# A change to a kernel

A Trainium2 kernel in raw Bass. Each change is traced through the code before it is run; then its result is given, and at the end why.

## The inputs

From the reference program:

~~~python
kernel_name = 'mk_early_fusion_d2_tok_img1024_r4_b6b0b3'
~~~

The reference program's inputs, by name, type and shape:

~~~text
x: float32 [32, 3, 96, 96]
txt: float32 [32, 32, 256]
L0_tok_ln1_g: float32 [768]
L0_tok_ln1_b: float32 [768]
L0_tok_W_proj: float32 [768, 256]
L0_tok_b_proj: float32 [256]
L0_tok_ln2_g: float32 [256]
L0_tok_ln2_b: float32 [256]
L0_tok_cls_token: float32 [1, 1, 256]
L0_tok_pos_emb: float32 [1, 37, 256]
L0_attn_w_qkv: float32 [256, 768]
L0_attn_w_proj: float32 [256, 256]
L0_attn_b_proj: float32 [256]
L0_ffn_Wr: float32 [256, 8]
L0_ffn_W1: float32 [8, 256, 1024]
L0_ffn_W2: float32 [8, 1024, 256]
L1_attn_weight: float32 [4096, 256]
L1_ffn_clip_x: float32 [1]
L1_ffn_clip_down: float32 [1]
L1_ffn_w_gate: float32 [704, 256]
L1_ffn_w_up: float32 [704, 256]
L1_ffn_w_down: float32 [256, 704]
~~~

## The kernel

This version passes the check below. Parts that the changes do not touch are left out, as marked.

~~~python
from contextlib import ExitStack
import concourse.bass as bass
from concourse import mybir
F32 = mybir.dt.float32
F32R = mybir.dt.float32r
BF16 = mybir.dt.bfloat16
I32 = mybir.dt.int32
U32 = mybir.dt.uint32
ALU = mybir.AluOpType
ACT = mybir.ActivationFunctionType
X = mybir.AxisListType.X
EPS = 1e-5
NB = 32
NPT = 36
NT = 69
D = 256
NH = 16
HD = D // NH
HP = 32
PAIRS = NB // 2
SIDE = 6
PIX = 16
ROWS = 3 * PIX
NE = 8
CAP = NB * NT // NE
# ... lines 26 to 36 left out
        def _(sp):
            for s in used:
                sp.sem_clear(s)
def tokens(nc, k, ins):
    with ExitStack() as ctx:
        sb = lambda n, s, d=F32: ctx.enter_context(nc.sbuf_tensor(n, s, d))
        used = []
        sem = lambda n: used.append(ctx.enter_context(nc.semaphore(n))) or used[-1]
        img = [sb("img_hi", [128, ROWS, 96]), sb("img_lo", [64, ROWS, 96])]
        size = [128, 64]
        xn = [sb("xn_hi", [128, SIDE, ROWS * PIX]), sb("xn_lo", [64, SIDE, ROWS * PIX])]
# ... lines 48 to 56 left out
        st = [sb(f"tok_st{g}", [size[g], SIDE, 2, 6]) for g in range(2)]
        mv = [sb(f"tok_mv{g}", [size[g], SIDE, 2]) for g in range(2)]
        rs = [sb(f"tok_rs{g}", [size[g], SIDE]) for g in range(2)]
        xt = [sb(f"tok_xt{i}", [128, 6, 384]) for i in range(2)]
        zt = sb("tok_zt", [128, 2, NB, NPT])
        st2 = sb("tok_st2", [NPT, NB, 6])
        mv2 = sb("tok_mv2", [NPT, NB, 2])
# ... lines 64 to 66 left out
        s_w = sem("s_tok_w")
# ... lines 68 to 72 left out
        s_st = sem("s_tok_stats")
        s_mv = sem("s_tok_meanvar")
        s_ve = sem("s_tok_vareps")
        s_rs = sem("s_tok_rstd")
# ... lines 77 to 79 left out
        s_z = sem("s_tok_z")
        s_ze = sem("s_tok_z_evacuated")
        s_zt = sem("s_tok_z_tokens")
        s_st2 = sem("s_tok_stats2")
        s_mv2 = sem("s_tok_meanvar2")
        s_ve2 = sem("s_tok_vareps2")
        s_rs2 = sem("s_tok_rstd2")
        s_zn = sem("s_tok_zn")
        zero = sb("zero", [92, 6 * D])
        s_zero = sem("s_zero")
        bk = k.bank
        block = ctx.enter_context(nc.Block())
# ... lines 92 to 242 left out
    sb = lambda n, s, d=F32: ctx.enter_context(nc.sbuf_tensor(n, s, d))
# ... lines 244 to 272 left out
        sb = lambda n, s, d=F32: ctx.enter_context(nc.sbuf_tensor(n, s, d))
        used = []
        sem = lambda n: used.append(ctx.enter_context(nc.semaphore(n))) or used[-1]
        two = lambda n, s, d=F32: [sb(f"{n}{i}", s, d) for i in range(2)]
        four = lambda n, s, d=F32: [sb(f"{n}{i}", s, d) for i in range(4)]
        H = k.H
        st = two("at_st", [NT, 2, 6])
        mv = two("at_mv", [NT, 2, 2])
        rs = two("at_rs", [NT, 2])
# ... lines 282 to 293 left out
        s_st, s_mv, s_ve, s_rs, s_hn = (sem(f"s_at_{n}") for n in ("stats", "meanvar", "vareps", "rstd", "hn"))
# ... lines 295 to 297 left out
        s_S, s_mx, s_sub, s_exp, s_sum, s_rc, s_nrm = (
            sem(f"s_at_{n}") for n in ("scores", "max", "sub", "exp", "sum", "recip", "norm"))
        s_T, s_te, s_PV, s_xa, s_xd, s_hb = (
            sem(f"s_at_{n}") for n in ("turned", "turned_sb", "pv", "out_by_act", "out_by_dve", "bias"))
# ... lines 302 to 305 left out
        LAST = PAIRS - 1
        HT, Q, K, V, PROJ, BACK = range(6)
# ... lines 308 to 343 left out
        block = ctx.enter_context(nc.Block())
# ... lines 345 to 383 left out
            def turn(i, q, u):
                n = unit(i, q, u)
                pe.wait_ge(s_nrm, n + 1)
                if not (isinstance(n, int) and n == 0):
                    pe.wait_ge(s_te, n)
                for h in range(8):
                    x = pe.transpose(tb[0:NT, h // 4, NT * (h % 4):NT * (h % 4) + NT],
                                     eb[u][:, NT * h:NT * h + NT], k.ident[0:NT, 0:NT])
                x.then_inc(s_T, 1)
# ... lines 393 to 467 left out
            def turned(i, q, u):
                act.wait_ge(s_T, unit(i, q, u) + 1)
                copy(ets[u % 2][:].rearrange("p (c t) -> p c t", c=2), tb[0:NT, :, 0:CW]).then_inc(s_te, 1)
# ... lines 471 to 620 left out
def route(nc, k, ins):
    G = 4
    with ExitStack() as ctx:
        sb = lambda n, s, d=F32: ctx.enter_context(nc.sbuf_tensor(n, s, d))
        used = []
        sem = lambda n: used.append(ctx.enter_context(nc.semaphore(n))) or used[-1]
        two = lambda n, s, d=F32: [sb(f"{n}{i}", s, d) for i in range(2)]
# ... lines 628 to 632 left out
        st = two("rt_st", [NT, G, 6])
        mv = two("rt_mv", [NT, G, 2])
        rs = two("rt_rs", [NT, G])
        xm = two("rt_x", [NT, G, D])
        xT = two("rt_xT", [128, 2, G * NT])
# ... lines 638 to 640 left out
        ix = sb("rt_expert", [NT, G])
# ... lines 642 to 648 left out
        sl = two("rt_slot", [NT, G], U32)
        se = sb("rt_sum", [NT, G])
        s_w, s_c, s_st, s_ve, s_rs, s_x = (sem(f"s_rt_{n}") for n in ("w", "const", "stats", "vareps", "rstd", "x"))
        s_T, s_xT, s_lg, s_ch, s_dl, s_e = (
            sem(f"s_rt_{n}") for n in ("turned", "xT", "logits", "step", "less", "exp"))
        s_oh, s_rk, s_sl = (sem(f"s_rt_{n}") for n in ("onehot", "rank", "slot"))
        s_sc = [sem(f"s_rt_scattered{i}") for i in range(2)]
# ... lines 656 to 665 stand in the diff
                sp.wait_ge(s_sc[q], 16 * G * GN // 2)
        @block.tensor
        def _(pe):
            def group(i, q):
                n = i * 2 + q
                pe.wait_ge(s_x, n + 1)
                if not (isinstance(i, int) and i == 0 and q == 0):
                    pe.wait_ge(s_xT, n)
# ... lines 674 to 679 left out
                for j in range(G):
                    for c in range(2):
                        x = pe.matmul(bk[2 + q][0:NT, NE * j:NE * j + NE], xT[q][:, c, NT * j:NT * j + NT],
# ... lines 683 to 685 left out
                o = bk[4 + q][0:NT, 0:G * NE]
                pe.matmul(o, tri[:], oh[q][:].rearrange("p g e -> p (g e)"), start=True, stop=False)
                pe.matmul(o, ones[:], seen[q][:].rearrange("p g e -> p (g e)"), start=False,
                          stop=True).then_inc(s_rk, 1)
# ... lines 690 to 698 stand in the diff
                n = i * 2 + q
                act.wait_ge(s_T, n + 1)
                act.activation(xT[q][:], k.ps[:, 0:2, 0:G * NT], ACT.Copy).then_inc(s_xT, 1)
                act.wait_ge(s_dl, n + 1)
# ... lines 703 to 711 stand in the diff
                pool.wait_ge(s_ve, i * 2 + (q + 1))
                pool.tensor_tensor(rs[q][:], rs[q][:], k.mhalf[0:NT, 0:G], ALU.pow).then_inc(s_rs, 1)
            def scatter(i, q):
                pool.wait_ge(s_sl, i * 2 + (q + 1))
                pool.sem_inc(k.s_hold, 1)
                for j in range(G):
# ... lines 718 to 723 stand in the diff
            pool.wait_ge(s_c, 2)
# ... lines 725 to 743 left out
        def _(dve):
# ... lines 745 to 765 left out
                def step(x):
                    n[0] += 1
                    x.then_inc(s_ch, 1)
                    dve.wait_ge(s_ch, i * (2 * STEPS) + (q * STEPS + n[0]))
# ... lines 770 to 824 left out
            ln_stats(0, 1)
# ... lines 826 to 831 stand in the diff
    clear(nc, used)
def expert_weights(sp, k, ins, e, q):
    pick = lambda n: ins[n][bass.ds(e, 1), :, :].rearrange("a r c -> (a r) c")
    sp.dma_start(k.w1[q][:], pick("L0_ffn_W1").rearrange("(c p) f -> p c f", p=128)).then_inc(k.s_w1[q], 16)
    sp.dma_start(k.w2[q][:], pick("L0_ffn_W2").rearrange("(f p) d -> p f d", p=128)).then_inc(k.s_w2[q], 16)
def experts(nc, k, ins):
    R, J = 92, 3
    NF = FF // 128
    with ExitStack() as ctx:
        sb = lambda n, s, d=F32: ctx.enter_context(nc.sbuf_tensor(n, s, d))
        sem = lambda n: ctx.enter_context(nc.semaphore(n))
        two = lambda n, s, d=F32: [sb(f"{n}{i}", s, d) for i in range(2)]
        xe = two("ex_x", [R, J, D])
        xT = two("ex_xT", [128, 2, CAP])
# ... lines 846 to 852 left out
        s_T, s_xT, s_h, s_y, s_yT, s_B, s_ye = (
            sem(f"s_ex_{n}") for n in ("turned", "xT", "hidden", "y", "yT", "back", "y_sb"))
        s_hs = [sem("s_ex_h_by_act"), sem("s_ex_h_by_dve")]
        s_out = [sem(f"s_ex_out{i}") for i in range(2)]
        bk = k.bank
        LAST = NE // 2 - 1
# ... lines 859 to 861 left out
        block = ctx.enter_context(nc.Block())
        @block.gpsimd
        def _(pool):
            tied_weights(nc, k, ins, pool, wst, s_win, s_whi, s_wlo)
        @block.sync
        def _(sp):
            def load(i, q):
                if not (isinstance(i, int) and i == 0):
                    sp.wait_ge(s_T, i * 2 + (q - 1))
                sp.dma_start(xe[q][:], pick(xd, i * 2 + q)).then_inc(s_xe[q], 16)
            def weights(i, q):
# ... lines 873 to 890 left out
            def turn(i, q):
                n = i * 2 + q
                pe.wait_ge(s_xe[q], i * 16 + 16)
                if not (isinstance(i, int) and i == 0 and q == 0):
                    pe.wait_ge(s_xT, n)
                for c in range(2):
                    for j in range(J):
                        x = pe.transpose(bk[c][:, R * j:R * j + R], xe[q][:, j, 128 * c:128 * c + 128],
                                         k.ident[0:R, 0:R])
                x.then_inc(s_T, 1)
# ... lines 901 to 947 left out
        def _(act):
            def expert(i, q):
                n = i * 2 + q
                for f in range(0, NF, 2):
                    act.wait_ge(s_h, n * NF + f + 1)
                    act.activation(hid[q][:, f, :], bk[2][:, 0:CAP], ACT.Relu).then_inc(s_hs[0], 1)
                act.wait_ge(s_y, n + 1)
                act.activation(yT[q][:], k.ps[:, 4:6, 0:CAP], ACT.Copy).then_inc(s_yT, 1)
            with act.Fori(0, NE // 2) as i:
                expert(i, 0)
                expert(i, 1)
# ... lines 959 to 983 left out
def tied_weights(nc, k, ins, pool, wst, s_in, s_hi, s_lo):
    w = ins["L1_attn_weight"].rearrange("(h c p) e -> p h c e", c=2, p=128)
    def load(g):
        pool.dma_start(wst[g % 2][:], w[:, 4 * g:4 * g + 4]).then_inc(s_in[g % 2], 16)
    load(0)
    load(1)
    for g in range(4):
        flat = lambda t: t.rearrange("p h c e -> p (h c e)")
        hi, lo, src = flat(k.wlh[:, 4 * g:4 * g + 4]), flat(k.wll[:, 4 * g:4 * g + 4]), flat(wst[g % 2][:])
# ... lines 993 to 1000 left out
def tied_attention(nc, k, ins):
    with ExitStack() as ctx:
        sb = lambda n, s, d=F32: ctx.enter_context(nc.sbuf_tensor(n, s, d))
        used = []
        sem = lambda n: used.append(ctx.enter_context(nc.semaphore(n))) or used[-1]
        two = lambda n, s, d=F32: [sb(f"{n}{i}", s, d) for i in range(2)]
# ... lines 1007 to 1009 left out
        st = sb("ta_st", [NT, 2, 6])
        mv = sb("ta_mv", [NT, 2, 2])
        rs = sb("ta_rs", [NT, 2])
        xn = two("ta_x", [NT, 2, D])
# ... lines 1014 to 1025 left out
        s_z, s_sl, s_row, s_st, s_mv, s_ve, s_rs, s_xn = (
            sem(f"s_ta_{n}") for n in ("zeroed", "slot", "row_added", "stats", "mv", "vareps", "rstd", "x"))
        s_yg = [sem(f"s_ta_rows{p}") for p in range(2)]
        s_xh, s_xl, s_F, s_yT = (sem(f"s_ta_{n}") for n in ("xhi", "xlo", "front", "yT"))
        s_yd, s_S, s_exp, s_sum, s_rc, s_nrm, s_T, s_ah, s_al = (
            sem(f"s_ta_{n}") for n in ("ydiag", "scores", "exp", "sum", "recip", "norm", "turned", "at_hi", "at_lo"))
        s_av, s_oh, s_ol = (sem(f"s_ta_{n}") for n in ("av", "o_hi", "o_lo"))
        s_W0 = sem("s_ta_first_half_by_w")
# ... lines 1034 to 1039 stand in the diff
        wb = [k.bank[6], k.bank[7]]
        QUADS = NB // 4
        LAST = QUADS - 1
        zero = lambda n: isinstance(n, int) and n == 0
        def later(Q, u, d):
            if u + d < 8:
                return Q, u + d
            if isinstance(Q, int) and Q == LAST:
# ... lines 1048 to 1056 left out
        block = ctx.enter_context(nc.Block())
# ... lines 1058 to 1086 left out
            def turn(Q, u):
                n = unit(Q, u)
                pe.wait_ge(s_nrm, n + 1)
                if not zero(n):
                    pe.wait_ge(s_al, n)
                for h in range(8):
                    x = pe.transpose(tb[0:NT, h // 4, NT * (h % 4):NT * (h % 4) + NT],
                                     eb[u % 4][:, NT * h:NT * h + NT], k.ident[0:NT, 0:NT])
                x.then_inc(s_T, 1)
# ... lines 1096 to 1185 left out
            def turned(Q, u):
                act.wait_ge(s_T, unit(Q, u) + 1)
                copy(ah[u % 2][:].rearrange("p (c t) -> p c t", c=2), tb[0:NT, :, 0:CW]).then_inc(s_ah, 1)
# ... lines 1189 to 1223 left out
        def _(dve):
# ... lines 1225 to 1260 left out
            def turned(Q, u):
                dve.wait_ge(s_ah, unit(Q, u) + 1)
                r = lambda t: t.rearrange("p (c t) -> p c t", c=2)
                dve.tensor_tensor(r(al[u % 2][:]), tb[0:NT, :, 0:CW], r(ah[u % 2][:]),
                                  ALU.subtract).then_inc(s_al, 1)
            def values(Q, u, c):
# ... lines 1267 to 1269 left out
                dve.tensor_tensor(r(ol), vb[:, :, 0:CW].rearrange("p j (h t) -> p j h t", h=4), r(oh),
                                  ALU.subtract).then_inc(s_ol, 1)
            def add(Q, p):
# ... lines 1273 to 1278 stand in the diff
                    n1 = later(Q, u, 1)
                    if not first and u in (2, 3):
                        add(Q - 1, u - 2)
# ... lines 1282 to 1285 left out
                        ln_apply(Q + 1, (u - 3) // 2)
                    if nxt and u in (1, 3):
# ... lines 1288 to 1302 stand in the diff
                if not zero(Q):
                    pool.wait_ge(s_row, Q * 2 + (p - 1))
                    pool.sem_inc(k.s_hold, 1)
                pool.tensor_copy(sl[p][:], k.slot[:, bass.ds(Q * 4 + 2 * p, 2)]).then_inc(s_sl, 1)
                pool.wait_ge(s_sl, Q * 2 + (p + 1))
                pool.sem_inc(k.s_hold, 1)
                for j in range(2):
                    pool.indirect_dma_start(out=yg[p][j][:], out_offset=None, in_=k.yd[:],
                                            in_offset=bass.IndirectOffsetOnAxis(sl[p][:, j:j + 1], 0),
                                            bounds_check=NE * CAP - 1, oob_is_err=False).then_inc(s_yg[p], 16)
# ... lines 1313 to 1318 stand in the diff
                pool.tensor_tensor(xl[:, v, :], xn[p][:], xh[:, v, :], ALU.subtract).then_inc(s_xl, 1)
            def diagonal(Q, u):
# ... lines 1321 to 1334 left out
            def quad(Q, first, nxt):
                for u in range(8):
# ... lines 1337 to 1343 left out
                    if not first and u == 0:
                        x_low(Q, 1)
                    if nxt and u in (0, 1):
# ... lines 1347 to 1352 stand in the diff
            pool.wait_ge(s_z, 4)
            rows(0, 0)
            rows(0, 1)
            rstd(0, 0)
            rstd(0, 1)
            for u in range(3):
                diagonal(0, u)
            x_low(0, 0)
# ... lines 1361 to 1372 stand in the diff
    GT = G * NT
# ... lines 1374 to 1396 stand in the diff
        ih = sb("ml_ih", [128, 1])
# ... lines 1398 to 1533 stand in the diff
            xq = [c2.enter_context(nc.sbuf_tensor(f"ml_xq{i}", [NT, G, D], F32)) for i in range(2)]
            xb = [c2.enter_context(nc.sbuf_tensor(f"ml_xb{i}", [NT, G, D], BF16)) for i in range(2)]
# ... lines 1536 to 1543 stand in the diff
                def _(pool):
# ... lines 1545 to 1550 stand in the diff
                def _(pe):
                    def group(i, q):
                        n = i * 2 + q
                        pe.wait_ge(s_xb, n + 1)
                        if not (isinstance(i, int) and i == 0 and q == 0):
                            pe.wait_ge(s_xT, n)
# ... lines 1557 to 1583 left out
                def _(act):
                    def whole(i, q):
                        n = i * 2 + q
                        act.wait_ge(s_q2, n + 1)
                        if not (isinstance(i, int) and i == 0):
                            act.wait_ge(s_T, n - 1)
                        act.activation(xb[q][:], xq[q][:], ACT.Identity, bias=magic[0:NT, 0:1]).then_inc(s_xb, 1)
                    def group(i, q, nxt):
# ... lines 1592 to 1598 left out
                        for m in range(MI):
# ... lines 1600 to 1604 left out
                            act.activation(gt[m % 2][0:p, :], bk[2 + m % 2][0:p, 0:GT], ACT.Silu,
                                           scale=sg[0:p, m:m + 1]).then_inc(s_gt, 1)
                            if m == 2 and nxt:
                                whole(*((i, 1) if q == 0 else (i + 1, 0)))
                    act.wait_ge(s_z, 3)
# ... lines 1610 to 1612 left out
                    with act.Fori(1, GN // 2 - 1) as i:
                        group(i, 0, True)
                        group(i, 1, True)
                    group(GN // 2 - 1, 0, True)
                    group(GN // 2 - 1, 1, False)
# ... lines 1618 to 1631 stand in the diff
                            scaled(*((i, 1) if q == 0 else (i + 1, 0)))
                        for m in range(MI):
                            r = n * MI + m
                            p = PART[m]
                            dve.wait_ge(s_up, r + 1)
                            dve.wait_ge(s_gt, r + 1)
                            h = hh[0:p, m, bass.ds(i * (2 * GT) + q * GT, GT)]
                            dve.scalar_tensor_tensor(h, bk[4 + m % 2][0:p, 0:GT], su[0:p, m:m + 1],
                                                     gt[m % 2][0:p, :], ALU.mult, ALU.mult).then_inc(s_h, 1)
                            dve.wait_ge(s_h, r + 1)
                            dve.tensor_reduce(hmx[0:p, bass.ds(r, 1)], h, X, ALU.max,
                                              apply_absolute_value=True).then_inc(s_mx, 1)
# ... lines 1644 to 1659 left out
        with ExitStack() as c2:
# ... lines 1661 to 1663 left out
            magic = c2.enter_context(nc.sbuf_tensor("ml_magic2", [128, 1], F32))
            s_z, s_q1, s_q2, s_hb, s_D, s_dn, s_res = (
                sem(f"s_md_{n}") for n in ("zero", "q1", "q2", "hb", "down", "scaled", "residual"))
# ... lines 1667 to 1669 left out
                def _(sp):
                    with sp.Fori(0, GN) as g:
                        sp.wait_ge(s_res, g + 1)
                        for a, b, c in ((0, NPT, 1), (NPT, NPT + 1, 0), (NPT + 1, NT, NPT + 1)):
                            sp.dma_start(out[bass.ds(g * G, G), c:c + b - a, :].rearrange("b s d -> s b d"),
                                         k.H[a:b, bass.ds(g * G, G), :]).then_inc(s_out, 16)
                    sp.wait_ge(s_out, 48 * GN)
                @block.gpsimd
                def _(pool):
                    pool.memset(magic[:], -ROUND).then_inc(s_z, 1)
                    with pool.Fori(0, GN // 2) as i:
                        for q in range(2):
                            pool.wait_ge(s_dn, i * (2 * G) + (q * G + G))
                            h = k.samples(i * (2 * G) + q * G, G)
                            pool.tensor_tensor(h, h, dn[q][:].rearrange("p j d -> p (j d)"), ALU.add).then_inc(s_res, 1)
# ... lines 1685 to 1695 left out
                    def group(i, q, nxt):
                        if nxt:
                            scaled(*((i, 1) if q == 0 else (i + 1, 0)))
                        if not (isinstance(i, int) and i == 0):
                            dve.wait_ge(s_res, i * 2 + (q - 1))
                        for j in range(G):
                            dve.wait_ge(s_D, i * (2 * G) + (q * G + j + 1))
                            dve.tensor_tensor(dn[q][:, j, :], bk[j % 4][0:NT, 0:D], srow[:], ALU.mult).then_inc(s_dn, 1)
# ... lines 1704 to 1712 left out
                def _(act):
                    act.wait_ge(s_z, 1)
                    def whole(i, q):
                        n = i * 2 + q
                        act.wait_ge(s_q2, n + 1)
                        if not (isinstance(i, int) and i == 0):
                            act.wait_ge(s_D, i * (2 * G) + (q * G - G))
                        act.activation(hb[q][:, :, :, 0:NT].rearrange("p m j t -> p (m j) t"),
                                       hq[q][:].rearrange("p m (j t) -> p (m j) t", j=G), ACT.Identity,
                                       bias=magic[:, 0:1]).then_inc(s_hb, 1)
                    whole(0, 0)
                    whole(0, 1)
                    with act.Fori(1, GN // 2) as i:
                        whole(i, 0)
                        whole(i, 1)
                @block.tensor
                def _(pe):
                    def group(i, q):
                        pe.wait_ge(s_hb, i * 2 + (q + 1))
                        for j in range(G):
                            if not (isinstance(i, int) and i == 0 and q == 0):
                                pe.wait_ge(s_dn, i * (2 * G) + (q * G + j - G + 1))
                            for m in range(MI):
                                p = PART[m]
                                x = pe.matmul(bk[j % 4][0:NT, 0:D], hb[q][0:p, m, j, 0:NT], wdT[0:p, m, :],
                                              start=(m == 0), stop=(m == MI - 1))
                            x.then_inc(s_D, 1)
                    group(0, 0)
                    group(0, 1)
                    with pe.Fori(1, GN // 2) as i:
                        group(i, 0)
                        group(i, 1)
def build(nc, ins, out, stages):
    with ExitStack() as ctx:
        sb = lambda n, s, d=F32: ctx.enter_context(nc.sbuf_tensor(n, s, d))
        sem = lambda n: ctx.enter_context(nc.semaphore(n))
        k = Shared()
        k.ps = ctx.enter_context(nc.psum_tensor("ps", [128, 8, 512], F32))
        k.bank = [k.ps[:, b, :] for b in range(8)]
        k.H = sb("H", [NT, NB, D])
        k.sample = lambda b: k.H[:, bass.ds(b, 1), :].rearrange("p a d -> p (a d)")
        k.samples = lambda b, n: k.H[:, bass.ds(b, n), :].rearrange("p a d -> p (a d)")
        k.ident = sb("ident", [128, 128])
        k.mhalf = sb("minus_half", [128, 8])
        k.mask = sb("head_mask", [128, 8])
        k.sem = sem
        k.s_go = sem("s_constants")
        k.s_hold = sem("s_waits_held")
        constants(nc, k, sem)
        k.slot = sb("slot", [NT, NB], U32)
        k.gate = sb("gate", [NT, NB])
# ... lines 1764 to 1769 stand in the diff
        if stages > 1:
            attention(nc, k, ins)
        attn.close()
        if stages > 2:
            with ExitStack() as tied:
                k.wlh = tied.enter_context(nc.sbuf_tensor("tied_w_hi", [128, NH, 2, D], F32R))
                k.wll = tied.enter_context(nc.sbuf_tensor("tied_w_lo", [128, NH, 2, D], F32R))
# ... lines 1777 to 1810 left out
        def _(sp):
            for a, b, c in ((0, NPT, 1), (NPT, NPT + 1, 0), (NPT + 1, NT, NPT + 1)):
                sp.dma_start(out[:, c:c + b - a, :].rearrange("b s d -> s b d"), k.H[a:b, :, :]).then_inc(s_out, 16)
            sp.wait_ge(k.s_xd0, k.xd0)
            sp.wait_ge(s_out, 48)
# ... lines 1816 to 1835 left out
~~~

## The check

Each version is built for the chip and then run in the instruction-level simulator with its race detector on. The run must end, and the outputs must be finite and agree with the reference within bounds. A version can fail by a data race, a semaphore race, a deadlock, NaN or inf, wrong values, a read of memory that it has not written, or a refusal by the build. The simulator fills memory that was never written with NaN and refuses most reads of bytes that still belong to an earlier tile. The race detector takes semaphore waits and drains, with what follows from them, as order. Queue order serves between TensorE's matmuls and transposes, except in the row-tile case below; on another engine it does not order a compute instruction's write after an earlier compute instruction's read, whatever the distance. It also counts as data races, when nothing orders them, two engines on one PSUM bank and 32-partition quadrant, reads included; two matmuls from different row tiles of one tiling mode into one bank and quadrant; and two Pool instructions in which different Q7 cores both read or both write the same 16 partitions, the cores being counted from each operand's start partition. A wait on an engine's compute instruction covers its earlier compute instructions. Most reads of SBUF or PSUM bytes last written under another tensor's name are refused, padding included.

## Change 1, to the kernel above

~~~diff
--- before.py
+++ after.py
@@ -656,10 +656,12 @@
         bk = k.bank
         GN = NB // G
         STEPS = 18
+        weights = MlpWeights(nc, k, ins, ctx, sem)
         block = ctx.enter_context(nc.Block())
         @block.sync
         def _(sp):
             sp.dma_start(wr[:], ins["L0_ffn_Wr"].rearrange("(c p) e -> p c e", p=128)).then_inc(s_w, 16)
+            weights.load(sp)
             for e in range(2):
                 expert_weights(sp, k, ins, e, e)
             for q in range(2):
@@ -690,9 +692,12 @@
             pe.wait_ge(s_w, 16)
             group(0, 0)
             group(0, 1)
-            with pe.Fori(1, GN // 2) as i:
+            with pe.Fori(1, GN // 2 - 1) as i:
                 group(i, 0)
                 group(i, 1)
+            weights.turn(pe)
+            group(GN // 2 - 1, 0)
+            group(GN // 2 - 1, 1)
         @block.scalar
         def _(act):
             def group(i, q):
@@ -703,9 +708,14 @@
                 act.activation(dl[q][:], dl[q][:], ACT.Exp).then_inc(s_e, 1)
             group(0, 0)
             group(0, 1)
-            with act.Fori(1, GN // 2) as i:
+            weights.whole(act)
+            with act.Fori(1, GN // 2 - 1) as i:
                 group(i, 0)
                 group(i, 1)
+            weights.turned(act)
+            group(GN // 2 - 1, 0)
+            group(GN // 2 - 1, 1)
+            weights.sigmoid(act)
         @block.gpsimd
         def _(pool):
             def rstd(i, q):
@@ -718,6 +728,7 @@
                     pool.indirect_dma_start(out=k.xd[:], out_offset=bass.IndirectOffsetOnAxis(sl[q][:, j:j + 1], 0),
                                             in_=xm[q][:, j, :], in_offset=None, bounds_check=NE * CAP - 1,
                                             oob_is_err=False).then_inc(s_sc[q], 16)
+            weights.pads(pool)
             pool.memset(ones[:], 1.0)
             pool.memset(tri[:], 1.0).then_inc(s_c, 1)
             pool.iota(lane_i[:], pattern=[[0, G], [1, NE]], base=0, channel_multiplier=0).then_inc(s_c, 1)
@@ -826,6 +837,7 @@
             ln_apply(0, 0)
             dve.wait_ge(s_c, 5)
             groups(0, True)
+            weights.scales(dve)
             with dve.Fori(1, GN // 2 - 1) as i:
                 groups(i, True)
             groups(GN // 2 - 1, False)
@@ -1034,6 +1046,11 @@
         s_Wg = sem("s_ta_group_by_w")
         s_wT = [sem(f"s_ta_wT{e}") for e in range(2)]
         s_B, s_add = sem("s_ta_back"), sem("s_ta_added")
+        st2 = sb("ta_st2", [NT, 2, 6])
+        mv2 = sb("ta_mv2", [NT, 2, 2])
+        y2 = sb("ta_y2", [NT, 2, D])
+        s_st2, s_mv2, s_ve2, s_rs2, s_y2, s_mx, s_z2 = (
+            sem(f"s_ta_next_{n}") for n in ("stats", "mv", "vareps", "rstd", "y", "max", "zeroed"))
         sc = k.ps[:, 0:2, :]
         tb = k.ps[:, 2:4, :]
         vb = k.ps[:, 4:6, :]
@@ -1273,6 +1290,33 @@
                 dve.wait_ge(s_B, Q * 2 + (p + 1))
                 h = k.samples(Q * 4 + 2 * p, 2)
                 dve.tensor_tensor(h, h, vb[0:NT, 0, :], ALU.add).then_inc(s_add, 1)
+            def next_stats(Q, p):
+                m = Q * 2 + (p + 1)
+                dve.wait_ge(s_add, m)
+                dve.sem_inc(k.s_hold, 1)
+                for j in range(2):
+                    x = dve.bn_stats(st2[:, j, :], k.sample(Q * 4 + (2 * p + j)))
+                x.then_inc(s_st2, 1)
+                dve.wait_ge(s_st2, m)
+                dve.sem_inc(k.s_hold, 1)
+                for j in range(2):
+                    x = dve.bn_aggr(mv2[:, j, :], st2[:, j, :])
+                x.then_inc(s_mv2, 1)
+                dve.wait_ge(s_mv2, m)
+                dve.tensor_scalar(k.rs[:, bass.ds(Q * 4 + 2 * p, 2)], mv2[:, :, 1], EPS, None, ALU.add)
+                dve.tensor_copy(k.mv[:, bass.ds(Q * 4 + 2 * p, 2), :].rearrange("p a s -> p (a s)"),
+                                mv2[:].rearrange("p a s -> p (a s)")).then_inc(s_ve2, 1)
+            def next_max(Q, p):
+                m = Q * 2 + (p + 1)
+                dve.wait_ge(s_rs2, m)
+                for j in range(2):
+                    b = Q * 4 + (2 * p + j)
+                    x = dve.tensor_scalar(y2[:, j, :], k.sample(b), k.mv[:, bass.ds(b, 1), 0],
+                                          k.rs[:, bass.ds(b, 1)], ALU.subtract, ALU.mult)
+                x.then_inc(s_y2, 1)
+                dve.wait_ge(s_y2, m)
+                dve.tensor_reduce(k.amx[0:NT, bass.ds(Q * 4 + 2 * p, 2)], y2[:], X, ALU.max,
+                                  apply_absolute_value=True).then_inc(s_mx, 1)
             def quad(Q, first, nxt):
                 for u in range(8):
                     turned(Q, u)
@@ -1288,15 +1332,25 @@
                         add_rows(Q + 1, (u - 1) // 2)
                     if nxt and u in (2, 4):
                         ln_stats(Q + 1, (u - 2) // 2)
+                    if not first and u in (4, 6):
+                        next_stats(Q - 1, (u - 4) // 2)
+                    if not first and u in (5, 7):
+                        next_max(Q - 1, (u - 5) // 2)
                     values(Q, u, 1)
+            dve.memset(k.amx[:], 0.0).then_inc(s_z2, 1)
+            dve.wait_ge(s_z2, 1)
             for p in range(2):
                 add_rows(0, p)
                 ln_stats(0, p)
                 ln_apply(0, p)
             sums(0, 0)
             all_quads(dve, quad)
-            add(LAST, 0)
-            add(LAST, 1)
+            for p in range(2):
+                add(LAST, p)
+                next_stats(LAST, p)
+            next_max(LAST, 0)
+            dve.wait_ge(s_mx, 2 * LAST + 1)
+            next_max(LAST, 1)
         @block.gpsimd
         def _(pool):
             def rows(Q, p):
@@ -1313,6 +1367,10 @@
             def rstd(Q, p):
                 pool.wait_ge(s_ve, Q * 2 + (p + 1))
                 pool.tensor_tensor(rs[:], rs[:], k.mhalf[0:NT, 0:2], ALU.pow).then_inc(s_rs, 1)
+            def next_rstd(Q, p):
+                pool.wait_ge(s_ve2, Q * 2 + (p + 1))
+                v = k.rs[:, bass.ds(Q * 4 + 2 * p, 2)]
+                pool.tensor_tensor(v, v, k.mhalf[0:NT, 0:2], ALU.pow).then_inc(s_rs2, 1)
             def x_low(Q, p):
                 pool.wait_ge(s_xh, Q * 2 + (p + 1))
                 v = slice(2 * p, 2 * p + 2)
@@ -1347,6 +1405,8 @@
                         rows(Q + 1, u)
                     if nxt and u in (2, 4):
                         rstd(Q + 1, (u - 2) // 2)
+                    if not first and u in (4, 6):
+                        next_rstd(Q - 1, (u - 4) // 2)
             for p in range(2):
                 for j in range(2):
                     pool.memset(yg[p][j][:], 0.0).then_inc(s_z, 1)
@@ -1361,12 +1421,125 @@
             x_low(0, 1)
             norm(0, 0)
             all_quads(pool, quad)
+            next_rstd(LAST, 0)
+            next_rstd(LAST, 1)
     clear(nc, used)
 QMAX = 127.0
 ROUND = 1.5 * 2.0 ** 23
 FI = 704
 MI = (FI + 127) // 128
 PART = [min(128, FI - 128 * m) for m in range(MI)]
+def mlp_tables(nc, k, sb, sem):
+    k.identb = sb("ml_ident", [128, 128], BF16)
+    k.wgT = sb("ml_wgT", [128, 2, FI], BF16)
+    k.wuT = sb("ml_wuT", [128, 2, FI], BF16)
+    k.wdT = sb("ml_wdT", [128, MI, D], BF16)
+    k.sg = sb("ml_sg", [128, MI])
+    k.su = sb("ml_su", [128, MI])
+    k.srow = sb("ml_srow", [NT, D])
+    k.sig = sb("ml_sig", [128, 2])
+    k.mv = sb("ml_mv", [NT, NB, 2])
+    k.rs = sb("ml_rs", [NT, NB])
+    k.amx = sb("ml_amx", [128, NB])
+class MlpWeights:
+    def __init__(self, nc, k, ins, ctx, sem):
+        sb = lambda n, s, d=F32: ctx.enter_context(nc.sbuf_tensor(n, s, d))
+        self.k, self.ins = k, ins
+        self.wg, self.wu = sb("mw_g", [128, MI, D]), sb("mw_u", [128, MI, D])
+        self.wd = sb("mw_d", [128, 2, FI])
+        self.wgb, self.wub = sb("mw_gb", [128, MI, D], BF16), sb("mw_ub", [128, MI, D], BF16)
+        self.wdb = sb("mw_db", [128, 2, FI], BF16)
+        self.sd = sb("mw_sd", [128, 2])
+        self.inv = sb("mw_inv", [128, 2 * MI + 2])
+        self.clip = sb("mw_clip", [128, 2])
+        self.magic = sb("mw_magic", [128, 2])
+        (self.s_w, self.s_z, self.s_id, self.s_ch, self.s_inv, self.s_r, self.s_q, self.s_T, self.s_e,
+         self.s_clip) = (sem(f"s_mw_{n}") for n in ("loaded", "zero", "ident", "step", "inverse", "rounded",
+                                                    "whole", "turned", "sb", "clip"))
+    def load(self, sp):
+        sp.wait_ge(self.s_z, 2)
+        for w, n in ((self.wg, "w_gate"), (self.wu, "w_up")):
+            src = self.ins[f"L1_ffn_{n}"]
+            sp.dma_start(w[:, 0:MI - 1, :], src[0:128 * (MI - 1), :]
+                         .rearrange("(m p) d -> p m d", p=128)).then_inc(self.s_w, 16)
+            sp.dma_start(w[0:PART[-1], MI - 1, :], src[128 * (MI - 1):FI, :]).then_inc(self.s_w, 16)
+        sp.dma_start(self.wd[:], self.ins["L1_ffn_w_down"].rearrange("(c p) i -> p c i", p=128)).then_inc(self.s_w, 16)
+        for j, n in enumerate(("x", "down")):
+            sp.dma_start(self.clip[:, j:j + 1], self.ins[f"L1_ffn_clip_{n}"].rearrange("(a b) -> a b", a=1)
+                         .broadcast_to([128, 1])).then_inc(self.s_clip, 16)
+    def pads(self, pool):
+        pool.memset(self.wg[:, MI - 1, :], 1.0).then_inc(self.s_z, 1)
+        pool.memset(self.wu[:, MI - 1, :], 1.0).then_inc(self.s_z, 1)
+        pool.memset(self.magic[:, 0:1], ROUND).then_inc(self.s_z, 1)
+        pool.memset(self.magic[:, 1:2], -ROUND).then_inc(self.s_z, 1)
+        pool.tensor_copy(self.k.identb[:], self.k.ident[:]).then_inc(self.s_id, 1)
+    def scales(self, dve):
+        k = self.k
+        dve.wait_ge(self.s_w, 80)
+        for w, s in ((self.wg, k.sg), (self.wu, k.su), (self.wd, self.sd)):
+            x = dve.tensor_reduce(s[:], w[:], X, ALU.max, apply_absolute_value=True)
+        x.then_inc(self.s_ch, 1)
+        dve.wait_ge(self.s_ch, 1)
+        for s in (k.sg, k.su, self.sd):
+            x = dve.tensor_scalar(s[:], s[:], 1.0 / QMAX, None, ALU.mult)
+        x.then_inc(self.s_ch, 1)
+        dve.wait_ge(self.s_ch, 2)
+        dve.reciprocal(self.inv[:, 0:MI], k.sg[:])
+        dve.reciprocal(self.inv[:, MI:2 * MI], k.su[:])
+        dve.reciprocal(self.inv[:, 2 * MI:2 * MI + 2], self.sd[:]).then_inc(self.s_inv, 1)
+    def sigmoid(self, act):
+        act.wait_ge(self.s_clip, 32)
+        act.activation(self.k.sig[:], self.clip[:], ACT.Sigmoid)
+    def whole(self, act):
+        act.wait_ge(self.s_inv, 1)
+        act.wait_ge(self.s_z, 4)
+        for w, o, m in ((self.wg, 0, MI), (self.wu, MI, MI), (self.wd, 2 * MI, 2)):
+            for j in range(m):
+                x = act.activation(w[:, j, :], w[:, j, :], ACT.Identity, bias=self.magic[:, 0:1],
+                                   scale=self.inv[:, o + j:o + j + 1])
+            x.then_inc(self.s_r, 1)
+        act.wait_ge(self.s_r, 3)
+        for w, b in ((self.wg, self.wgb), (self.wu, self.wub), (self.wd, self.wdb)):
+            act.activation(b[:].rearrange("p m d -> p (m d)"), w[:].rearrange("p m d -> p (m d)"), ACT.Identity,
+                           bias=self.magic[:, 1:2]).then_inc(self.s_q, 1)
+    def turn(self, pe):
+        k, bkb = self.k, [b.bitcast(BF16) for b in self.k.bank]
+        pe.wait_ge(self.s_id, 1)
+        pe.wait_ge(self.s_q, 3)
+        for t, b in enumerate((self.wgb, self.wub)):
+            if t:
+                pe.wait_ge(self.s_e, t)
+            for c in range(2):
+                for m in range(MI):
+                    x = pe.transpose(bkb[6 + c][:, 128 * m:128 * m + PART[m]],
+                                     b[0:PART[m], m, 128 * c:128 * c + 128],
+                                     k.identb[0:PART[m], 0:PART[m]])
+            x.then_inc(self.s_T, 1)
+        pe.wait_ge(self.s_e, 2)
+        for m in range(MI):
+            for c in range(2):
+                o = D * (m % 4) + 128 * c
+                x = pe.transpose(bkb[6 + m // 4][0:PART[m], o:o + 128],
+                                 self.wdb[:, c, 128 * m:128 * m + PART[m]], k.identb[:])
+        x.then_inc(self.s_T, 1)
+        pe.wait_ge(self.s_e, 3)
+        for c in range(2):
+            x = pe.matmul(k.bank[6][0:NT, 128 * c:128 * c + 128], self.sd[:, c:c + 1].broadcast_to([128, NT]),
+                          k.ident[:], start=True, stop=True)
+        x.then_inc(self.s_T, 1)
+    def turned(self, act):
+        k, bkb = self.k, [b.bitcast(BF16) for b in self.k.bank]
+        for t, w in enumerate((k.wgT, k.wuT)):
+            act.wait_ge(self.s_T, t + 1)
+            for c in range(2):
+                x = act.activation(w[:, c, :], bkb[6 + c][:, 0:FI], ACT.Copy)
+            x.then_inc(self.s_e, 1)
+        act.wait_ge(self.s_T, 3)
+        act.activation(k.wdT[:, 0:4, :].rearrange("p m d -> p (m d)"), bkb[6][:, 0:4 * D], ACT.Copy)
+        act.activation(k.wdT[:, 4, :], bkb[7][:, 0:D], ACT.Copy)
+        act.activation(k.wdT[0:PART[-1], 5, :], bkb[7][0:PART[-1], D:2 * D], ACT.Copy).then_inc(self.s_e, 1)
+        act.wait_ge(self.s_T, 4)
+        act.activation(k.srow[:], k.bank[6][0:NT, 0:D], ACT.Copy)
 def mlp(nc, k, ins, out):
     G = 4
     GN = NB // G
@@ -1374,23 +1547,11 @@
     with ExitStack() as ctx:
         sb = lambda n, s, d=F32: ctx.enter_context(nc.sbuf_tensor(n, s, d))
         sem = lambda n: ctx.enter_context(nc.semaphore(n))
-        two = lambda n, s, d=F32: [sb(f"{n}{i}", s, d) for i in range(2)]
-        identb = sb("ml_ident", [128, 128], BF16)
-        wgT = sb("ml_wgT", [128, 2, FI], BF16)
-        wuT = sb("ml_wuT", [128, 2, FI], BF16)
-        wdT = sb("ml_wdT", [128, MI, D], BF16)
-        sg = sb("ml_sg", [128, MI])
-        su = sb("ml_su", [128, MI])
-        sd = sb("ml_sd", [128, 2])
-        srow = sb("ml_srow", [NT, D])
-        clip = sb("ml_clip", [128, 2])
-        sig = sb("ml_sig", [128, 2])
-        amx = sb("ml_amx", [128, NB])
+        identb, wgT, wuT, wdT, sg, su, srow, sig = k.identb, k.wgT, k.wuT, k.wdT, k.sg, k.su, k.srow, k.sig
         gmx = sb("ml_gmx", [128, 1])
         amax = sb("ml_amax", [128, 1])
         sx = sb("ml_sx", [128, 1])
         ix = sb("ml_ix", [128, 1])
-        xn = sb("ml_x", [NT, NB, D])
         hh = sb("ml_h", [128, MI, NB * NT])
         hmx = sb("ml_hmx", [128, GN * MI])
         sh = sb("ml_sh", [128, 1])
@@ -1398,136 +1559,21 @@
         bk = k.bank
         bkb = [b.bitcast(BF16) for b in bk]
         with ExitStack() as c2:
-            wg = c2.enter_context(nc.sbuf_tensor("ml_wg", [128, MI, D], F32))
-            wu = c2.enter_context(nc.sbuf_tensor("ml_wu", [128, MI, D], F32))
-            wd = c2.enter_context(nc.sbuf_tensor("ml_wd", [128, 2, FI], F32))
-            wgb = c2.enter_context(nc.sbuf_tensor("ml_wgb", [128, MI, D], BF16))
-            wub = c2.enter_context(nc.sbuf_tensor("ml_wub", [128, MI, D], BF16))
-            wdb = c2.enter_context(nc.sbuf_tensor("ml_wdb", [128, 2, FI], BF16))
-            inv = c2.enter_context(nc.sbuf_tensor("ml_inv", [128, 2 * MI + 2], F32))
-            s_w, s_z, s_id, s_ch, s_q, s_T, s_e, s_clip = (
-                sem(f"s_mw_{n}") for n in ("loaded", "zero", "ident", "step", "whole", "turned", "sb", "clip"))
-            with nc.Block() as block:
-                @block.sync
-                def _(sp):
-                    sp.wait_ge(s_z, 2)
-                    for w, n in ((wg, "w_gate"), (wu, "w_up")):
-                        src = ins[f"L1_ffn_{n}"]
-                        sp.dma_start(w[:, 0:MI - 1, :], src[0:128 * (MI - 1), :]
-                                     .rearrange("(m p) d -> p m d", p=128)).then_inc(s_w, 16)
-                        sp.dma_start(w[0:PART[-1], MI - 1, :], src[128 * (MI - 1):FI, :]).then_inc(s_w, 16)
-                    sp.dma_start(wd[:], ins["L1_ffn_w_down"].rearrange("(c p) i -> p c i", p=128)).then_inc(s_w, 16)
-                    for j, n in enumerate(("x", "down")):
-                        sp.dma_start(clip[:, j:j + 1], ins[f"L1_ffn_clip_{n}"].rearrange("(a b) -> a b", a=1)
-                                     .broadcast_to([128, 1])).then_inc(s_clip, 16)
-                @block.gpsimd
-                def _(pool):
-                    pool.memset(wg[:, MI - 1, :], 1.0).then_inc(s_z, 1)
-                    pool.memset(wu[:, MI - 1, :], 1.0).then_inc(s_z, 1)
-                    pool.tensor_copy(identb[:], k.ident[:]).then_inc(s_id, 1)
-                @block.vector
-                def _(dve):
-                    n = [0]
-                    def step(x):
-                        n[0] += 1
-                        x.then_inc(s_ch, 1)
-                        dve.wait_ge(s_ch, n[0])
-                    dve.wait_ge(s_w, 80)
-                    for w, s in ((wg, sg), (wu, su), (wd, sd)):
-                        x = dve.tensor_reduce(s[:], w[:], X, ALU.max, apply_absolute_value=True)
-                    step(x)
-                    for s in (sg, su, sd):
-                        x = dve.tensor_scalar(s[:], s[:], 1.0 / QMAX, None, ALU.mult)
-                    step(x)
-                    dve.reciprocal(inv[:, 0:MI], sg[:])
-                    dve.reciprocal(inv[:, MI:2 * MI], su[:])
-                    step(dve.reciprocal(inv[:, 2 * MI:2 * MI + 2], sd[:]))
-                    for w, o, m in ((wg, 0, MI), (wu, MI, MI), (wd, 2 * MI, 2)):
-                        for j in range(m):
-                            x = dve.tensor_scalar(w[:, j, :], w[:, j, :], inv[:, o + j:o + j + 1], ROUND,
-                                                  ALU.mult, ALU.add)
-                    step(x)
-                    for w, b in ((wg, wgb), (wu, wub), (wd, wdb)):
-                        dve.tensor_scalar(b[:].rearrange("p m d -> p (m d)"), w[:].rearrange("p m d -> p (m d)"),
-                                          ROUND, QMAX, ALU.subtract, ALU.min).then_inc(s_q, 1)
-                @block.tensor
-                def _(pe):
-                    pe.wait_ge(s_id, 1)
-                    pe.wait_ge(s_q, 3)
-                    for w, b, o in ((wg, wgb, 0), (wu, wub, 2)):
-                        for c in range(2):
-                            for m in range(MI):
-                                x = pe.transpose(bkb[o + c][:, 128 * m:128 * m + PART[m]],
-                                                 b[0:PART[m], m, 128 * c:128 * c + 128],
-                                                 identb[0:PART[m], 0:PART[m]])
-                        x.then_inc(s_T, 1)
-                    for m in range(MI):
-                        for c in range(2):
-                            o = D * (m % 4) + 128 * c
-                            x = pe.transpose(bkb[4 + m // 4][0:PART[m], o:o + 128],
-                                             wdb[:, c, 128 * m:128 * m + PART[m]], identb[:])
-                    x.then_inc(s_T, 1)
-                    for c in range(2):
-                        x = pe.matmul(bk[6][0:NT, 128 * c:128 * c + 128], sd[:, c:c + 1].broadcast_to([128, NT]),
-                                      k.ident[:], start=True, stop=True)
-                    x.then_inc(s_T, 1)
-                @block.scalar
-                def _(act):
-                    act.wait_ge(s_clip, 32)
-                    act.activation(sig[:], clip[:], ACT.Sigmoid)
-                    for t, (w, o) in enumerate(((wgT, 0), (wuT, 2))):
-                        act.wait_ge(s_T, t + 1)
-                        for c in range(2):
-                            act.activation(w[:, c, :], bkb[o + c][:, 0:FI], ACT.Copy)
-                    act.wait_ge(s_T, 3)
-                    act.activation(wdT[:, 0:4, :].rearrange("p m d -> p (m d)"), bkb[4][:, 0:4 * D], ACT.Copy)
-                    act.activation(wdT[:, 4, :], bkb[5][:, 0:D], ACT.Copy)
-                    act.activation(wdT[0:PART[-1], 5, :], bkb[5][0:PART[-1], D:2 * D], ACT.Copy)
-                    act.wait_ge(s_T, 4)
-                    act.activation(srow[:], bk[6][0:NT, 0:D], ACT.Copy)
-        with ExitStack() as c2:
-            st = c2.enter_context(nc.sbuf_tensor("ml_st", [NT, NB, 6], F32))
-            mv = c2.enter_context(nc.sbuf_tensor("ml_mv", [NT, NB, 2], F32))
-            rs = c2.enter_context(nc.sbuf_tensor("ml_rs", [NT, NB], F32))
-            s_z, s_st, s_mv, s_ve, s_rs, s_x, s_mx, s_g, s_gd = (
-                sem(f"s_ml_{n}") for n in
-                ("zero", "stats", "meanvar", "vareps", "rstd", "x", "max", "gmax", "scale"))
+            s_g, s_gd, s_i = (sem(f"s_ml_{n}") for n in ("gmax", "over_partitions", "inverse"))
             with nc.Block() as block:
                 @block.vector
                 def _(dve):
-                    with dve.Fori(0, NB) as b:
-                        dve.bn_stats(st[:, bass.ds(b, 1), :].rearrange("p a s -> p (a s)"), k.sample(b)).then_inc(s_st, 1)
-                    dve.wait_ge(s_st, NB)
-                    for b in range(NB):
-                        x = dve.bn_aggr(mv[:, b, :], st[:, b, :])
-                    x.then_inc(s_mv, 1)
-                    dve.wait_ge(s_mv, 1)
-                    dve.tensor_scalar(rs[:], mv[:, :, 1], EPS, None, ALU.add).then_inc(s_ve, 1)
-                    dve.memset(amx[:], 0.0).then_inc(s_z, 1)
-                    dve.wait_ge(s_z, 1)
-                    dve.wait_ge(s_rs, NB // 8)
-                    with dve.Fori(0, NB) as b:
-                        x1 = xn[:, bass.ds(b, 1), :].rearrange("p a d -> p (a d)")
-                        dve.tensor_scalar(x1, k.sample(b), mv[:, bass.ds(b, 1), 0], rs[:, bass.ds(b, 1)],
-                                          ALU.subtract, ALU.mult).then_inc(s_x, 1)
-                    with dve.Fori(0, GN) as g:
-                        dve.wait_ge(s_x, g * G + G)
-                        dve.tensor_reduce(amx[0:NT, bass.ds(g * G, G)], xn[:, bass.ds(g * G, G), :], X, ALU.max,
-                                          apply_absolute_value=True).then_inc(s_mx, 1)
-                    dve.wait_ge(s_mx, GN)
-                    dve.tensor_reduce(gmx[:], amx[:], X, ALU.max).then_inc(s_g, 1)
+                    dve.tensor_reduce(gmx[:], k.amx[:], X, ALU.max).then_inc(s_g, 1)
                     dve.wait_ge(s_gd, 1)
                     dve.scalar_tensor_tensor(sx[:], amax[:], 1.0 / QMAX, sig[:, 0:1], ALU.mult, ALU.mult).then_inc(s_g, 1)
                     dve.wait_ge(s_g, 2)
-                    dve.reciprocal(ix[:], sx[:])
+                    dve.reciprocal(ix[:], sx[:]).then_inc(s_i, 1)
                     dve.tensor_scalar(sg[:], sg[:], sx[:, 0:1], None, ALU.mult)
                     dve.tensor_scalar(su[:], su[:], sx[:, 0:1], None, ALU.mult)
+                    dve.wait_ge(s_i, 1)
+                    dve.tensor_scalar(k.rs[:], k.rs[:], ix[0:NT, 0:1], None, ALU.mult)
                 @block.gpsimd
                 def _(pool):
-                    pool.wait_ge(s_ve, 1)
-                    for j in range(NB // 8):
-                        v = rs[:, 8 * j:8 * j + 8]
-                        pool.tensor_tensor(v, v, k.mhalf[0:NT, :], ALU.pow).then_inc(s_rs, 1)
                     pool.wait_ge(s_g, 1)
                     pool.partition_all_reduce(amax[:], gmx[:], 128, bass.bass_isa.ReduceOp.max).then_inc(s_gd, 1)
         with ExitStack() as c2:
@@ -1536,8 +1582,8 @@
             xT = [c2.enter_context(nc.sbuf_tensor(f"ml_xT{i}", [128, 2, GT], BF16)) for i in range(2)]
             gt = [c2.enter_context(nc.sbuf_tensor(f"ml_gt{i}", [128, GT], F32)) for i in range(2)]
             magic = c2.enter_context(nc.sbuf_tensor("ml_magic", [128, 1], F32))
-            s_z, s_q1, s_q2, s_xb, s_T, s_xT, s_gate, s_up, s_gt, s_h, s_mx, s_g, s_gd = (
-                sem(f"s_mg_{n}") for n in ("zero", "q1", "q2", "xb", "turned", "xT", "gate", "up", "silu", "h", "max",
+            s_z, s_q0, s_q1, s_q2, s_xb, s_T, s_xT, s_gate, s_up, s_gt, s_h, s_mx, s_g, s_gd = (
+                sem(f"s_mg_{n}") for n in ("zero", "scaled", "clipped", "rounded", "xb", "turned", "xT", "gate", "up", "silu", "h", "max",
                                            "gmax", "scale"))
             with nc.Block() as block:
                 @block.gpsimd
@@ -1545,6 +1591,18 @@
                     pool.memset(hmx[:], 0.0).then_inc(s_z, 1)
                     pool.memset(hh[:, MI - 1, :], 0.0).then_inc(s_z, 1)
                     pool.memset(magic[:], -ROUND).then_inc(s_z, 1)
+                    def rounded(i, q):
+                        n = i * 2 + q
+                        v = xq[q][:].rearrange("p j d -> p (j d)")
+                        pool.wait_ge(s_q0, n + 1)
+                        pool.sem_inc(k.s_hold, 1)
+                        pool.tensor_scalar(v, v, QMAX, -QMAX - 1.0, ALU.min, ALU.max).then_inc(s_q1, 1)
+                        pool.wait_ge(s_q1, n + 1)
+                        pool.sem_inc(k.s_hold, 1)
+                        pool.tensor_scalar(v, v, ROUND, None, ALU.add).then_inc(s_q2, 1)
+                    with pool.Fori(0, GN // 2) as i:
+                        rounded(i, 0)
+                        rounded(i, 1)
                     pool.wait_ge(s_g, 1)
                     pool.partition_all_reduce(amax[:], gmx[:], 128, bass.bass_isa.ReduceOp.max).then_inc(s_gd, 1)
                 @block.tensor
@@ -1618,14 +1676,13 @@
                 @block.vector
                 def _(dve):
                     def scaled(i, q):
-                        n = i * 2 + q
                         if not (isinstance(i, int) and i == 0):
-                            dve.wait_ge(s_xb, n - 1)
-                        x4 = xn[:, bass.ds(i * (2 * G) + q * G, G), :].rearrange("p j d -> p (j d)")
-                        v = xq[q][:].rearrange("p j d -> p (j d)")
-                        dve.tensor_scalar(v, x4, ix[0:NT, 0:1], QMAX, ALU.mult, ALU.min).then_inc(s_q1, 1)
-                        dve.wait_ge(s_q1, n + 1)
-                        dve.tensor_scalar(v, v, -QMAX - 1.0, ROUND, ALU.max, ALU.add).then_inc(s_q2, 1)
+                            dve.wait_ge(s_xb, i * 2 + (q - 1))
+                        for j in range(G):
+                            b = i * (2 * G) + (q * G + j)
+                            x = dve.tensor_scalar(xq[q][:, j, :], k.sample(b), k.mv[:, bass.ds(b, 1), 0],
+                                                  k.rs[:, bass.ds(b, 1)], ALU.subtract, ALU.mult)
+                        x.then_inc(s_q0, 1)
                     def group(i, q, nxt):
                         n = i * 2 + q
                         if nxt:
@@ -1764,6 +1821,7 @@
         k.xd = nc.dram_tensor("expert_rows", (NE * CAP, D), F32).ap()
         k.yd = nc.dram_tensor("expert_outputs", (NE * CAP, D), F32).ap()
         k.s_xd0 = sem("s_table_zeroed")
+        mlp_tables(nc, k, sb, sem)
         attn = ExitStack()
         attention_tables(nc, k, attn)
         tokens(nc, k, ins)
~~~

### Trace

1. The hunks in order.
 - Route: constructs `MlpWeights` (fp32 `wg`, `wu`, `wd`, bf16 copies, ten `s_mw_*` semaphores). SP gets `load`. PE and ACT peel trip 3 around `turn`/`turned`, and ACT also gets `whole` and `sigmoid`. Pool gets `pads`. DVE gets `scales`. Banks 6 and 7 are used.
 - Tied attention: `st2`, `mv2`, `y2` and seven semaphores. DVE gets `next_stats` and `next_max`, Pool gets `next_rstd`, and there is a `k.amx` memset and a new tail.
 - `mlp_tables`: eleven long-lived tensors, allocated before attention.
 - mlp: weight and LN blocks removed. `k.rs` is multiplied by `ix`. Pool gets `rounded`, and DVE `scaled` reads H, `k.mv` and `k.rs`.

2. Loads. `pads` memsets row block 5 of `wg` and `wu`, with s_z reaching 1 and 2. SP waits `s_z, 2` before any weight DMA, so the 64-partition DMA cannot meet the memset. Five DMAs give 5*16 = 80, and DVE waits `s_w, 80`. The two clip DMAs give 32, and `sigmoid` waits 32. Only full totals are waited for, as the Trainium skill's page on DMA bandwidth and descriptors requires. `identb` is copied from `k.ident`, which `constants` writes before the tokens and attention blocks. Its printed semaphore is `s_go`, with the details left out.

3. `scales`. Three reduces, then `s_ch` 1; three in-place multiplies, then `s_ch` 2; three reciprocals, with `s_inv` on the last. Each stage waits on the last instruction of the one before, and that covers the earlier ones. Partitions 64..127 of block 5 hold 1.0, so their scale is 1/127 and the reciprocal is finite.

4. `whole`. ACT waits `s_inv, 1`, then `s_z, 4`, which covers both magic columns. It overwrites `w` only after DVE has read it, through s_inv. 6+6+2 activations raise s_r three times; `act.wait_ge(self.s_r, 3)` precedes the second pass. Does the lost `min QMAX` matter? |w|*inv is at most 127 plus a few ulp, and adding ROUND gives 127. The Trainium skill's ScalarE page says the affine is one fused multiply-add with a single rounding. Against the former two roundings only near-ties can move, by one step.

5. `turn` and `turned`. PE waits s_id 1 and s_q 3.
 - t=0 fills banks 6 and 7, columns 0..703 of 1024 bf16, and s_T is 1. ACT reads both and s_e is 1.
 - t=1 waits s_e 1, and s_T is 2.
 - `wait_ge(self.s_e, 2)` guards the wd transposes. m=0..3 fills bank 6 up to column 1023. m=4 and 5 go to bank 7, the latter on 64 partitions. ACT reads exactly those rows, then s_e is 3.
 - The `sd` matmuls follow s_e 3 and write 69 rows by 256 fp32 columns, and ACT reads them after s_T 4.
 - The printed route banks are 0,1, 2+q and 4+q, so 6 and 7 have no other user in the printed lines. `sd` reaches PE through s_inv and s_q.
 - Both `start=True` halves are single matmuls, so clearing bits loses nothing.

6. Can route deadlock? ACT stops in `whole` until DVE passes `groups(0, True)`. PE can enter group(1,0) and stall on ACT's copy. DVE's groups(0) would have to need an ACT result of group 1 to close a cycle. Its body is partly left out; the counts printed for ACT's group (s_xT, then s_dl) belong to the same group. Later, PE is in `turn` while ACT finishes group (2,1), whose PE work was issued before `turn`. PE trips are 0, {1,2}, 3, and ACT's are the same. No cycle appears in the printed lines.

7. Clearing. `MlpWeights` receives route's own `sem`, which appends to `used`, so `clear(nc, used)` covers them. `s_ta_next_*` use the tied one likewise.

8. `next_stats` counts. Quad Q=1: add(0,0) at u=2 and add(0,1) at u=3 make s_add 1 and 2. next_stats(0,0) at u=4 waits 1, and next_stats(0,1) at u=6 waits 2. At Q=4: m = 7 and 8, with six earlier increments. Tail: LAST=7, m = 15 and 16 directly after each `add`. All these increments come from DVE in order.

9. Reuse of `st2` and `mv2`. Can the bn_stats at u=6 overwrite `st2` while the u=4 bn_aggr reads it? `dve.wait_ge(s_mv2, m)` lies between. Can bn_aggr overwrite `mv2` under the earlier `tensor_copy`? That copy was issued before the new bn_stats, whose completion `dve.wait_ge(s_st2, m)` awaits. Closed in the quads and the tail.

10. Reuse of `y2`. next_max(Q-1,0) at u=5 ends in a reduce reading `y2`; next_max(Q-1,1) at u=7 writes it. Queue order does not serve for this. Between them stands next_stats at u=6, with bn_stats issued after that reduce and a wait on `s_st2`, which covers it. From u=7 to the next quad's u=5 the u=4 stats wait does the same. In the tail both stats precede both maxima, so that cover is missing; there `dve.wait_ge(s_mx, 2 * LAST + 1)` stands. Seven quads give 14, and next_max(7,0) makes 15, equal to 2*7+1.

11. The rstd path. DVE writes `k.rs` columns, then `k.mv`, with s_ve2 on the second covering the first. Pool's `next_rstd` waits `s_ve2`, and DVE waits `s_rs2` before reading both. Does Pool reach it? Pool's u=4 call follows its `rstd(Q+1, 1)`, which DVE feeds in its own u=4 before next_stats. DVE's next_max at u=5 needs Pool's end of u=4, and the old `ln_apply` at u=5 already needs Pool's rstd there. At u=7 DVE needs Pool's end of u=6. Pool's `diagonal` and `norm` bodies are partly left out; DVE has issued its own u=6 work by then, `sums` included. No cycle is visible.

12. `k.amx`. The memset is waited through s_z2 before any column is written. 8*2*2 = 32 columns are covered, and partitions 69..127 remain 0.

13. mlp first block. gmx, then Pool's reduction, then `sx` with s_g 2, `ix` with s_i 1, and then `k.rs` times `ix`. `sig`, `sg` and `su` come from route under the same names. `amax` and `sx` are ordered by s_gd and s_g.

14. `scaled` and `rounded`. DVE waits `s_xb, i*2+(q-1)`: for n=2 that is 1, so ACT has read `xq[0]`. ACT ran only after Pool's s_q2, so Pool is finished with the buffer too. Pool: wait s_q0 n+1, clip, wait s_q1 n+1, add ROUND, s_q2. ACT waits s_q2 n+1. Four trips of two give 8, matching GN. Both Pool ops use fp32 SBUF from partition 0, which is legal. Pool's final s_g wait follows its eight groups, and DVE raises s_g after them. Values: (x-mean)*(rstd*ix) differs from the old product in last bits only, so an occasional step may move at a tie. The clip still runs from -128 to 127 before rounding.

15. Are removed names still used? `sd`, `clip`, `amx`, `xn` and `two` are absent from the later printed mlp lines; `srow`, `wdT`, `sg`, `su` and `sig` are rebound. `xn` leaves mlp, freeing 32 KiB there.

16. Space. The long-lived tables cost 256+2816+2816+3072+24+24+1024+8+256+128+128 = 10552 bytes per partition, during tied attention too, where the two tied weights hold 64 KiB and H 32 KiB. Route gains 26880 bytes of weights and copies. Full totals need left-out declarations, so they cannot be formed.

17. Weighing. The riskiest new access is the `y2` rewrite, closed by the `s_st2` wait inside the quads and by the `s_mx` wait of 15 in the tail. No printed line shows a race, a missing writer or a cycle. What remains is unseen space in attention or tied attention and rounding at ties. The forecast is that the version passes.

Verdict before the run: it passes the check (chance of passing: 77 in 100).

### Result

The version passed the check.

## Why change 1 passed

A near version failed with a data race:

~~~text
RaceCondition: Single-core race (core 0)
WRITE(ta_y2) without proper synchronization with prior op READ(ta_y2) which is DVE instruction #1722, but this WRITE is only synchronized with DVE instructions through #1721.
Prior Instruction I-6728 : DVE TensorReduce wait:S[s_ta_next_y]>=15 out=[dt.float32@ml_amx_set+28:[[32, 69], [1, 2]]] in=[dt.float32@ta_y2_set:[[512, 69], [256, 2], [1, 256]]] op=AluOpType.max axis=AxisListType.X apply_absolute_value=True  update:S[s_ta_next_max]++1
[cut]
~~~

From that version to this one:

~~~diff
--- before.py
+++ after.py
@@ -1349,6 +1349,7 @@
                 add(LAST, p)
                 next_stats(LAST, p)
-            for p in range(2):
-                next_max(LAST, p)
+            next_max(LAST, 0)
+            dve.wait_ge(s_mx, 2 * LAST + 1)
+            next_max(LAST, 1)
         @block.gpsimd
         def _(pool):
~~~

The easiest place to break was the single buffer `y2` in the DVE tail. Each `next_max` rewrites it, and its closing `tensor_reduce` reads it. By the check's stated rule, queue order on DVE does not order a write after an earlier read.

Inside the quads, a `next_stats` stands between two maxima. Its `dve.wait_ge(s_st2, m)` awaits a bn_stats issued after the earlier reduce, so it covers that reduce. In the tail both `next_stats` calls come before both maxima, and that cover is gone.

`dve.wait_ge(s_mx, 2 * LAST + 1)` replaces it: seven quads raise `s_mx` to 14, and `next_max(LAST, 0)` makes 15.

The near version lacks only this wait. Its message names the reduce I-6728, waiting `s_ta_next_y` for 15 and writing `ml_amx` from element 28, which is 7*4: `next_max(LAST, 0)`. That reduce is DVE #1722, and the blamed write is ordered only through #1721. The writer is not named; it is likely the first `tensor_scalar` of `next_max(LAST, 1)`. That call's `s_rs2` wait for 16 cannot help, because Pool's sixteenth increment depends on DVE work issued before the reduce.

The simulator pass settles nothing about the chip.

The trace in hindsight. The forecast was right. Step 10 decided it: it found the missing cover in the tail and closed it with the `s_mx` count of 15, and the near version's run confirms that this wait is needed. Steps 6 and 11 rested partly on left-out route, `diagonal`, `norm` and `sums` lines; step 11 also placed `ln_apply` at u=5, though its condition is not printed. Step 2 took the write of `k.ident` from the unseen body of `constants`. Step 16 left the space total open. The result settles these doubts for the check: no deadlock, the space suffices, and the one-step rounding differences of steps 4 and 14 stay within bounds.

To carry over. When a DVE loop body is unrolled into a tail in a different order, check for each single buffer that a wait covering the last read still stands before the next write, because the wait that did so in the loop may belong to a call that has moved.
